# A change to a kernel

A Trainium2 kernel in raw Bass. Each change is traced through the code before it is run; then its result is given, and at the end why.

## The inputs

From the reference program:

~~~python
kernel_name = 'mk_conv_seq_d4_conv_nhwc256_r2_e030a0'
~~~

The reference program's inputs, by name, type and shape:

~~~text
x: float32 [4, 64, 128, 128]
L0_conv_w1: float32 [16, 64]
L0_conv_bn1_gamma: float32 [16]
L0_conv_bn1_beta: float32 [16]
L0_conv_bn1_mean: float32 [16]
L0_conv_bn1_var: float32 [16]
L0_conv_x_min: float32 [16, 4]
L0_conv_x_max: float32 [16, 4]
L0_conv_y_min: float32 [16, 4]
L0_conv_y_max: float32 [16, 4]
L0_conv_bn2_gamma: float32 [64]
L0_conv_bn2_beta: float32 [64]
L0_conv_bn2_mean: float32 [64]
L0_conv_bn2_var: float32 [64]
L1_conv_ln1_w: float32 [4, 64]
L1_conv_ln1_b: float32 [4, 64]
L1_conv_ln2_w: float32 [4, 64]
L1_conv_ln2_b: float32 [4, 64]
L1_conv_w1: float32 [4, 2, 64, 64]
L1_conv_w2: float32 [4, 2, 64, 64]
L1_conv_b1: float32 [4, 2, 64]
L1_conv_b2: float32 [4, 2, 64]
L1_conv_mlp_w1: float32 [4, 64, 256]
L1_conv_mlp_b1: float32 [4, 256]
L1_conv_mlp_w2: float32 [4, 256, 64]
L1_conv_mlp_b2: float32 [4, 64]
L2_conv_w1: float32 [16, 64]
L2_conv_bn1_gamma: float32 [16]
L2_conv_bn1_beta: float32 [16]
L2_conv_bn1_mean: float32 [16]
L2_conv_bn1_var: float32 [16]
L2_conv_x_min: float32 [16, 4]
L2_conv_x_max: float32 [16, 4]
L2_conv_y_min: float32 [16, 4]
L2_conv_y_max: float32 [16, 4]
L2_conv_bn2_gamma: float32 [64]
L2_conv_bn2_beta: float32 [64]
L2_conv_bn2_mean: float32 [64]
L2_conv_bn2_var: float32 [64]
L3_conv_w1: float32 [16, 64]
L3_conv_bn1_gamma: float32 [16]
L3_conv_bn1_beta: float32 [16]
L3_conv_bn1_mean: float32 [16]
L3_conv_bn1_var: float32 [16]
L3_conv_x_min: float32 [16, 4]
L3_conv_x_max: float32 [16, 4]
L3_conv_y_min: float32 [16, 4]
L3_conv_y_max: float32 [16, 4]
L3_conv_bn2_gamma: float32 [64]
L3_conv_bn2_beta: float32 [64]
L3_conv_bn2_mean: float32 [64]
L3_conv_bn2_var: float32 [64]
~~~

## The kernel

This version passes the check below. Parts that the changes do not touch are left out, as marked.

~~~python
from contextlib import ExitStack
import numpy as np
import concourse.bass as bass
from concourse import mybir
F32 = mybir.dt.float32
F16 = mybir.dt.float16
I32 = mybir.dt.int32
ALU = mybir.AluOpType
ACT = mybir.ActivationFunctionType
AX = mybir.AxisListType
P = 128
B, C = 4, 64
NB = 4
K = C // NB
HALF = P // 2
L = 4
# ... lines 17 to 19 left out
THR = 0.01
BANK = 512
UNITS = 4 * B
RING = 8
U_ROWS = HALF // 4
U_CHUNKS = U_ROWS * P // BANK
# ... lines 26 to 57 left out
def chain(eng, sem, count, ins):
    count[0] += 1
    ins.then_inc(sem, 1)
# ... lines 61 to 69 left out
def box_layer(nc, layer, const, w, turns, src, dst, zd, s_par, s_z_out):
    tag = f"box{layer}"
    par_before, z_before = layer * 16 * N_PAR, layer * 16 * UNITS // 4
    with ExitStack() as ctx:
        def sb(name, shape):
            return ctx.enter_context(nc.sbuf_tensor(f"{tag}_{name}", shape, F32))
        def psum(name):
            return ctx.enter_context(nc.psum_tensor(f"{tag}_{name}", [P, BANK], F32))
        def sem(name):
            return ctx.enter_context(nc.semaphore(f"{tag}_{name}"))
# ... lines 80 to 111 left out
        s_f1, s_h1, s_f2, s_pre, s_sum, s_relu = (sem(n) for n in ("f1", "h1", "f2", "pre", "sum", "relu"))
# ... lines 113 to 133 left out
        with nc.Block() as block:
            @block.sync
            def _(sp):
                def load_unit(t):
# ... lines 138 to 140 left out
                    sp.dma_start(xc[0:C, t % RING, :].rearrange("c (p q) -> c p q", q=P),
                                 src["half"](b, 0)[:, j * U_ROWS:(j + 1) * U_ROWS, :]).then_inc(s_unit[t % RING], 16)
# ... lines 143 to 178 left out
            def _(pool):
# ... lines 180 to 187 left out
                def store_unit(t):
                    b, part = divmod(t, UNITS // B)
                    pool.wait_ge((s_z_dve, s_z_act)[t % 2], t // 2 + 1)
                    to = zd[b].rearrange("k (t j r) q -> t j k (r q)", t=UNITS // B, j=2 * U_CHUNKS)[part]
                    pool.dma_start(to, zs[:, t % 4, :]).then_inc(s_z_out[t % 4], 16)
                def make_raw(i, u):
                    if not is_first_group(i):
                        pool.wait_ge(s_taps, i * 3 + u - 2)
                    for axis in range(2):
                        e = edges[:, axis, :, bass.ds((i * 3 + u) * NB, NB)]
                        d = delta[:, axis, None, None, :].broadcast_to([P, 2, NB, P])
                        ins = nc.gpsimd.tensor_tensor(raw[:, u, 2 * axis:2 * axis + 2], d,
                                                      e[:, :, :, None].broadcast_to([P, 2, NB, P]), ALU.add)
                    ins.then_inc(s_raw, 1)
# ... lines 202 to 216 left out
            def _(dve):
                n = [0]
                V = nc.vector
                def make_taps(i, u, part):
# ... lines 221 to 225 left out
                    elif part == 1:
# ... lines 227 to 230 left out
                        V.tensor_tensor(taps[:, u].rearrange("p a n i -> p a (n i)"), r[:, :, 0], r[:, :, 1],
                                        ALU.subtract).then_inc(s_taps, 1)
                dve.wait_ge(s_par1, 16 * 4)
                V.memset(w1bd[:], 0.0)
                V.tensor_scalar(inv1[:], bn1r[:, 1, :], BN1_EPS, None, ALU.add).then_inc(s_var1, 1)
# ... lines 236 to 238 left out
                for h in range(2):
                    V.tensor_tensor(w1bd[h * C:(h + 1) * C, h * K:(h + 1) * K], w1t[h * C:(h + 1) * C, :],
                                    inv1[h * C:(h + 1) * C, :], ALU.mult).then_inc(s_w1, 1)
                dve.wait_ge(s_par_c, 16 * 4)
                V.tensor_scalar(inv1c[:], bn1c[:, 0:1], BN1_EPS, None, ALU.add).then_inc(s_var, 1)
# ... lines 244 to 247 left out
                V.tensor_tensor(bias1[:, 1:2], bn1c[:, 3:4], bias1[:, 0:1], ALU.subtract).then_inc(s_bias1, 1)
                def second_bn():
                    dve.wait_ge(s_par, par_before + 16 * N_PAR)
                    V.tensor_scalar(t2[:, 0, :], bn2[:, 3, :], BN2_EPS, None, ALU.add).then_inc(s_var, 1)
# ... lines 252 to 261 left out
                    V.tensor_tensor(scale2, t2[:, 0, :], t2[:, 2, :], ALU.mult).then_inc(s_bn2, 1)
# ... lines 263 to 280 left out
                def group(i):
                    for l in range(steps(i)):
# ... lines 283 to 288 left out
                        V.tensor_tensor(summed[:, l % 2], pre[:, l % 2], res, ALU.add).then_inc(s_sum, 1)
# ... lines 290 to 294 left out
            def _(act):
# ... lines 296 to 299 left out
                def load_upper(t):
# ... lines 301 to 303 left out
                    act.dma_start(xc[C:P, t % RING, :].rearrange("c (p q) -> c p q", q=P),
                                  src["half"](b, 1)[:, j * U_ROWS:(j + 1) * U_ROWS, :]).then_inc(s_unit[t % RING], 16)
# ... lines 306 to 324 left out
                def second_bn(i, l):
# ... lines 326 to 330 left out
                    for n in range(NB):
                        ins = nc.scalar.activation(pre[:, l % 2, n], banks[2 + l % 3][:, n * P:(n + 1) * P], ACT.Relu,
                                                   bias=affine_k[:, u, 1, n:n + 1], scale=affine_k[:, u, 0, n:n + 1])
                    ins.then_inc(s_pre, 1)
# ... lines 335 to 349 left out
            def _(pe):
# ... lines 351 to 400 left out
def box_rows(nc, layer, const, w, src, dst, zd, s_par, s_z_out):
# ... lines 402 to 404 left out
    with ExitStack() as ctx:
        def sb(name, shape):
            return ctx.enter_context(nc.sbuf_tensor(f"{tag}_{name}", shape, F32))
        def psum(name):
            return ctx.enter_context(nc.psum_tensor(f"{tag}_{name}", [P, BANK], F32))
        def sem(name):
            return ctx.enter_context(nc.semaphore(f"{tag}_{name}"))
# ... lines 412 to 441 left out
        s_f1, s_h1, s_f2, s_pre, s_sum, s_relu = (sem(n) for n in ("f1", "h1", "f2", "pre", "sum", "relu"))
# ... lines 443 to 445 left out
        with nc.Block() as block:
            @block.sync
            def _(sp):
# ... lines 449 to 473 left out
            def _(pool):
# ... lines 475 to 482 left out
                def store_unit(t):
                    b, g = divmod(t, UNITS // B)
                    pool.wait_ge((s_z_dve, s_z_act)[t % 2], t // 2 + 1)
                    to = zd[b].rearrange("k (g j r) q -> g j k (r q)", g=UNITS // B, j=8)[g]
                    pool.dma_start(to, zs[:, t % 4]).then_inc(s_z_out[t % 4], 16)
                def make_raw(k):
                    if k >= 2:
                        pool.wait_ge(s_taps, k - 1)
                    for axis in range(2):
                        e = edges[:, axis, :, k * NB:(k + 1) * NB]
                        d = delta[:, axis, None, None, :].broadcast_to([P, 2, NB, P])
                        ins = nc.gpsimd.tensor_tensor(raw[:, k % 2, 2 * axis:2 * axis + 2], d,
                                                      e[:, :, :, None].broadcast_to([P, 2, NB, P]), ALU.add)
                    ins.then_inc(s_raw, 1)
# ... lines 497 to 506 left out
            def _(dve):
                n = [0]
                V = nc.vector
                def make_taps(k, part):
# ... lines 511 to 514 left out
                    else:
# ... lines 516 to 518 left out
                        V.tensor_tensor(taps[:, k % 3].rearrange("p a n i -> p a (n i)"), r[:, :, 0], r[:, :, 1],
                                        ALU.subtract).then_inc(s_taps, 1)
                dve.wait_ge(s_par1, 16 * 4)
                V.memset(w1bd[:], 0.0)
                V.tensor_scalar(inv1[:], bn1r[:, 1, :], BN1_EPS, None, ALU.add).then_inc(s_var1, 1)
# ... lines 524 to 526 left out
                for h in range(2):
                    V.tensor_tensor(w1bd[h * C:(h + 1) * C, h * K:(h + 1) * K], w1t[h * C:(h + 1) * C, :],
                                    inv1[h * C:(h + 1) * C, :], ALU.mult).then_inc(s_w1, 1)
                dve.wait_ge(s_par_c, 16 * 4)
                V.tensor_scalar(inv1c[:], bn1c[:, 0:1], BN1_EPS, None, ALU.add).then_inc(s_var, 1)
# ... lines 532 to 535 left out
                V.tensor_tensor(bias1[:, 1:2], bn1c[:, 3:4], bias1[:, 0:1], ALU.subtract).then_inc(s_bias1, 1)
                def second_bn():
                    dve.wait_ge(s_par, par_before + 16 * N_PAR)
                    V.tensor_scalar(t2[:, 0, :], bn2[:, 3, :], BN2_EPS, None, ALU.add).then_inc(s_var, 1)
# ... lines 540 to 549 left out
                    V.tensor_tensor(scale2, t2[:, 0, :], t2[:, 2, :], ALU.mult).then_inc(s_bn2, 1)
# ... lines 551 to 574 left out
                for s in range(STEPS):
# ... lines 576 to 578 left out
                    V.tensor_tensor(summed[:, s % 2], pre[:, s % 2], res, ALU.add).then_inc(s_sum, 1)
# ... lines 580 to 583 left out
            def _(act):
# ... lines 585 to 611 left out
                def second_bn(s):
# ... lines 613 to 616 left out
                    for n in range(NB):
                        c = k * NB + n
                        ins = nc.scalar.activation(pre[:, s % 2, n], banks[2 + s % 3][:, n * P:(n + 1) * P], ACT.Relu,
                                                   bias=bias2[:, c:c + 1], scale=scale2[:, c:c + 1])
                    ins.then_inc(s_pre, 1)
# ... lines 622 to 635 left out
            def _(pe):
# ... lines 637 to 693 left out
N_CHUNK = 17
GROUPS = C // 4
HB = 8
BLOCKS = P // HB
SH = 2 * HB
LOADS = 4
# ... lines 700 to 709 stand in the diff
    return n // 2 % L
def fresh(n):
    return n < 0 or layer_of(n) == L - 1
# ... lines 713 to 728 stand in the diff
    return 1 if i == 0 else 4
def first_kw(i):
    return HALF if i == 0 else 4 * (i - 1)
def strip_row(k, u):
    return 112 - SH * k if u else SH * k
def block_row(q):
    return strip_row(q // 4, q // 2 % 2) + q % 2 * HB
def strip_pieces(k, u):
    if not u:
        return [(0, SH * k, SH)]
    return [(0, 113 - SH * k, SH)] if k else [(0, 113, SH - 1), (SH - 1, HALF, 1)]
def has_second(number):
    return 0 <= number < SETS * RUNS
# ... lines 742 to 750 stand in the diff
    if j:
        dve.wait_ge(step, n[0])
    if j == 0:
        ins = V.scalar_tensor_tensor(out=v, in0=total, scalar=-1.0 / (C * C), in1=total, op0=ALU.mult, op1=ALU.mult)
    elif j == 1:
        ins = V.scalar_tensor_tensor(out=v, in0=total_sq, scalar=1.0 / C, in1=v, op0=ALU.mult, op1=ALU.add)
    elif j == 2:
        ins = V.tensor_scalar(v, v, 0.0, LN_EPS, ALU.max, ALU.add)
    elif j == 3:
# ... lines 760 to 771 stand in the diff
    with ExitStack() as ctx:
        def sb(name, shape, dtype=F32):
            return ctx.enter_context(nc.sbuf_tensor(f"a_{name}", shape, dtype))
        def sem(name):
            s = ctx.enter_context(nc.semaphore(f"a_{name}"))
            sems.append(s)
            return s
        def psum(name, cols=BANK):
            return ctx.enter_context(nc.psum_tensor(f"a_{name}", [P, cols], F32))
# ... lines 781 to 783 left out
        bank = [psum(f"bank{i}") for i in range(4)]
# ... lines 785 to 789 left out
        delta = sb("delta", [P, BANK])
        y2, yc = sb("y2", [P, 2, BANK]), sb("yc", [P, 2, BANK])
        sq = sb("sq", [P, SQ, SH, C])
        odd = sb("odd", [P, HB, C])
        upper = sb("upper", [P, C, SH])
        stage = sb("stage", [P, 2, SH, C])
# ... lines 796 to 802 stand in the diff
            sb(n, [P, P]) for n in ("ident", "dft_w", "dft_h", "dft_hi", "idft_e", "idft_o", "sym_e", "sym_o"))
        mix1_fold, mix2 = sb("mix1_fold", [P, L, P]), sb("mix2", [P, L, P])
        mix1_b, mix1_b0 = sb("mix1_b", [P, L]), sb("mix1_b0", [P, L])
        mix2_b = sb("mix2_b", [P, L, 2 * C])
        up_fold, up_b, up_b2 = sb("up_fold", [P, L, HID]), sb("up_b", [P, L, HC]), sb("up_b2", [P, L, HC])
        down, down_b = sb("down", [P, L, HC, C]), sb("down_b", [P, L])
# ... lines 809 to 820 left out
        s_sq, s_sq_read, s_root, s_y, s_fold = (sem(n) for n in ("sq", "sq_read", "root", "y", "fold"))
        s_zero, s_fw, s_g_dve, s_g_act = (sem(n) for n in ("zero", "fw", "g_dve", "g_act"))
        s_fh, s_xf, s_mix1, s_o1, s_mix2, s_o2 = (sem(n) for n in ("fh", "xf", "mix1", "o1", "mix2", "o2"))
        s_mag, s_top, s_masked, s_sym, s_ends = (sem(n) for n in ("mag", "top", "masked", "sym", "ends"))
        s_ih, s_iy = sem("ih"), [sem("iy_dve"), sem("iy_act")]
        s_iw, s_odd, s_even, s_x, s_x_up = (sem(n) for n in ("iw", "odd", "even", "x", "x_up"))
# ... lines 827 to 851 left out
        def parts(n, q, s, inverse, forward, spectrum, backward):
            for u in parts_in(q, s):
                if u < U_FORWARD:
                    if 0 <= n < RUNS:
                        inverse(n, INVERSES // 2 + u)
                elif 0 <= n + 1 < RUNS:
                    if u < U_SPECTRUM:
                        forward(n + 1, u - U_FORWARD)
                    elif u < U_BACKWARD:
                        spectrum(n + 1, u - U_SPECTRUM)
                    elif u < U_NEXT:
                        backward(n + 1, u - U_BACKWARD)
                    else:
                        inverse(n + 1, u - U_NEXT)
        with nc.Block() as block:
            @block.sync
            def _(sp):
                def load_raw(n):
                    if n >= 0:
                        sp.wait_ge(s_iw, INVERSES * n + 1)
# ... lines 872 to 874 left out
                def spill(n, k, u):
                    row = strip_row(k, u)
                    sp.wait_ge(s_res, BLOCKS * n + 4 * k + 2 * u + 2)
# ... lines 878 to 880 left out
                def store_stage(n, k, u):
                    sp.wait_ge(s_stage, 2 * (SETS * fresh_count(n) + k) + u + 1)
                    for a, h, m in strip_pieces(k, u):
                        sp.dma_start(dst[image_of(n + 2)][:, h:h + m], stage[:, u, a:a + m]).then_inc(s_stage_out[u], 16)
                def reload(n, k, u):
                    row = strip_row(k, u)
                    if n >= 1:
                        sp.wait_ge(s_spill[2 * k + u], spilled(k, u, n - 1))
                        if not fresh(n - 1) and has_first(SETS * (n + 1) + k):
                            sp.wait_ge(s_y, 2 * (SETS * (n + 1) + k) + u + 1)
# ... lines 891 to 898 left out
                    sp.dma_start(t[:], const[i]).then_inc(s_const, 16)
                load_raw(-1)
                for n, q in periods():
                    if q == 0 and n >= 0 and n + 2 < RUNS and fresh(n):
                        load_raw(n)
                    if q % 4 == 3 and 0 <= n < RUNS:
# ... lines 905 to 915 stand in the diff
                    if q % 4 == 1:
                        m, k = (n, q // 4 - 1) if q > 1 else (n - 1, SETS - 1)
                        if 0 <= m < RUNS:
                            spill(m, k, 1)
                for k in range(SETS):
                    for u in range(2):
                        sp.wait_ge(s_spill[2 * k + u], spilled(k, u, RUNS - 1))
            @block.gpsimd
            def _(pool):
                G = nc.gpsimd
                def inverse(n, j):
                    pool.wait_ge(s_odd, INVERSES * n + j + 1)
                    pool.wait_ge(s_even, INVERSES * n + j + 1)
                    lo, m = 120 - HB * j, HB if j else HB - 1
                    if j == 0:
                        G.tensor_tensor(x[:, P - 1:P], x[:, P - 1:P], odd[:, HB - 1:HB], ALU.add)
                    G.tensor_tensor(x[:, lo:lo + m], x[:, lo:lo + m], odd[:, 0:m], ALU.subtract).then_inc(s_x_up, 1)
                def other(n, i):
                    pass
                def normalise(i):
                    if i % 4 == 0:
                        pool.wait_ge(s_root, i // 4 - 1 - FIRST_ROOT + 1)
                    if i >= 2:
                        pool.wait_ge(s_tr, i - 1)
                    row, r = block_row(i % BLOCKS), (i // 4 - 1) % SETS
                    r = stat[:, 3, r, 0, i % 4 * HB:(i % 4 + 1) * HB]
                    G.tensor_tensor(rows(y2[:, i % 2]), x[:, row:row + HB], r[:, :, None].broadcast_to([P, HB, C]),
                                    ALU.mult).then_inc(s_y2, 1)
                def next_y(n, k, u):
                    number = SETS * (n + 2) + k
                    pool.wait_ge(s_root, number - 7 - FIRST_ROOT + 1)
                    if n >= 0 and k == 0:
                        pool.wait_ge(s_iw, INVERSES * n + 1)
                    if u and number:
                        pool.wait_ge(s_fold, number)
                    std = stat[:, 3, (number - 7) % SETS, 1, u * SH:(u + 1) * SH][:, None, :]
# ... lines 952 to 978 stand in the diff
                V = nc.vector
                for l in range(L):
                    dve.wait_ge(s_w[l], 16 * N_WLOAD)
                    V.tensor_scalar(mix2[C:P, l, 0:C], mix2[C:P, l, 0:C], -1.0, None, ALU.mult)
                    V.tensor_scalar(mix1[C:P, l, 0:C], mix1[C:P, l, 0:C], -1.0, None, ALU.mult).then_inc(s_wscaled, 1)
                    dve.wait_ge(s_wscaled, 2 * l + 1)
                    V.tensor_scalar(mix1_s[:, l], mix1[:, l], ln1[:, l, 0:1], None, ALU.mult)
                    V.tensor_scalar(up_s[:, l], up[:, l], ln2[:, l, 0:1], None, ALU.mult).then_inc(s_wscaled, 1)
                for l in range(L):
                    dve.wait_ge(s_wfold, l + 1)
                    V.tensor_copy(mix1_fold[:, l], bank[l][:, 0:P])
                    V.tensor_copy(up_fold[:, l], bank[l][:, P:P + HID])
                    V.scalar_tensor_tensor(out=mix1_b0[:, l:l + 1], in0=bank[l][:, P + HID:P + HID + 1], scalar=float(P),
                                           in1=mix1_b[:, l:l + 1], op0=ALU.mult, op1=ALU.add)
                    V.tensor_tensor(up_b2[:, l], bank[l][:, P + HID + 1:P + HID + 1 + HC], up_b[:, l], ALU.add
                                    ).then_inc(s_wready, 1)
                def inverse(n, j):
                    ev, od = rows(bank[2 * (j % 2)]), rows(bank[2 * (j % 2) + 1])
                    here, lo, m = slice(HB * j, HB * j + HB), 120 - HB * j, HB if j else HB - 1
# ... lines 998 to 1000 left out
                    dve.wait_ge(s_iw, INVERSES * n + j + 1)
                    V.tensor_tensor(x[:, here], ev, x[:, here], ALU.add)
                    V.tensor_tensor(x[:, lo:lo + m], ev[:, ::-1][:, 0:m], x[:, lo:lo + m], ALU.add).then_inc(s_even, 1)
                    dve.wait_ge(s_even, INVERSES * n + j + 1)
                    dve.wait_ge(s_odd, INVERSES * n + j + 1)
                    row = slice(HB * j + HB - m, HB * j + HB)
                    V.tensor_tensor(x[:, row], od[:, 0:m][:, ::-1], x[:, row], ALU.add).then_inc(s_x, 1)
                def forward(n, i):
                    if i % 2 == 0:
                        if i == 0:
                            if n:
                                dve.wait_ge(s_iw, INVERSES * n)
                            V.memset(g[0:HALF, 0:KW:KW - 1, 1, :], 0.0)
                            V.memset(g[HALF:P, 0:KW:KW - 1, 0, :], 0.0).then_inc(s_zero, 1)
                            dve.wait_ge(s_zero, 2 * n + 1)
                        dve.wait_ge(s_fw, GROUPS * n + i + 1)
                        copy_spectrum(i, V.tensor_copy, lambda o, a: V.tensor_scalar(o, a, -1.0, None, ALU.mult),
                                      dve, s_step, count).then_inc(s_g_dve, 1)
                def spectrum(n, t):
                    m1, before = y[n % 2], N_CHUNK * n
                    if t == 0:
                        dve.wait_ge(s_g_dve, GROUPS // 2 * (n + 1))
                        dve.wait_ge(s_g_act, GROUPS // 2 * (n + 1))
                        V.memset(g[HALF:HALF + 1, 0:KW:KW - 1, 1, :], 0.0).then_inc(s_zero, 1)
                    j = t - 2
                    if 0 <= j < N_CHUNK:
                        k = chunk(j)
# ... lines 1028 to 1034 stand in the diff
                    if t == 10:
                        dve.wait_ge(s_sym, n + 1)
                        V.tensor_copy(m1[:, :, 0:KW:KW - 1].rearrange("p c k -> p k c"),
                                      bank[1][:, 0:2 * C].rearrange("p (k c) -> p k c", k=2)).then_inc(s_ends, 1)
                    for j in ((t - 3,) if t < N_CHUNK + 1 else (t - 3, t - 2)):
# ... lines 1040 to 1062 stand in the diff
                    if i % 2 == 0:
                        dve.wait_ge(s_ih, GROUPS * n + i + 1)
                        V.tensor_copy(iy[:, :, 4 * i:4 * i + 4], four(bank[i % 4]).rearrange("p c h -> p h c")
                                      ).then_inc(s_iy[0], 1)
                def residual(i):
                    row = block_row(i % BLOCKS)
                    dve.wait_ge(s_back, i + 1)
                    V.tensor_tensor(x[:, row:row + HB], rows(result), x[:, row:row + HB], ALU.add).then_inc(s_res, 1)
                def sum_up(r, kind, u):
                    if kind == 1:
                        n, k = divmod(r + 1, SETS)
                        dve.wait_ge((s_x, s_x_up)[u], INVERSES * n + 2 * k + 2)
                        row = strip_row(k, u)
                        strip = x[:, row:row + SH]
                    else:
                        n, k = divmod(r + 7, SETS)
                        n -= 2
                        if fresh(n):
                            dve.wait_ge(s_stage, 2 * (SETS * fresh_count(n) + k) + u + 1)
                        else:
                            dve.wait_ge(s_res, BLOCKS * n + 4 * k + 2 * u + 2)
                        strip = strip_of(n, k, u)
                    i = squares_before(r, kind, u)
                    V.tensor_reduce(stat[:, 0, r % SETS, kind - 1, u * SH:(u + 1) * SH], strip, AX.X, ALU.add)
                    dve.wait_ge(s_sq, i + 1)
                    V.tensor_reduce(stat[:, 1, r % SETS, kind - 1, u * SH:(u + 1) * SH], sq[:, i % SQ], AX.X, ALU.add
# ... lines 1089 to 1095 stand in the diff
                        dve.wait_ge(s_y, 2 * (r + 3) + 2)
                    for j in range(ROOT_STEPS):
                        root_step(nc, dve, s_step, count, lambda p: stat[:, p, r % SETS, lo:hi, :], j)
# ... lines 1099 to 1122 stand in the diff
                count = [0]
                with nc.allow_non_contiguous_dma("small weights"):
                    act.dma_start(centre, const[CENTRE]).then_inc(s_const, 16)
                    for l in range(L):
                        loads = []
                        for t, n in ((mix1, "w1"), (mix2, "w2")):
                            for i in range(2):
# ... lines 1130 to 1146 left out
                def inverse(n, j):
                    act.wait_ge(s_iw, INVERSES * n + j + 1)
                    act.wait_ge(s_x_up, INVERSES * n + j)
                    A(odd[:].rearrange("p h c -> p (h c)"), bank[2 * (j % 2) + 1][:], ACT.Copy).then_inc(s_odd, 1)
                def forward(n, i):
                    if i % 2 == 1:
# ... lines 1153 to 1155 left out
                        copy_spectrum(i, lambda o, a: A(o, a, ACT.Copy), lambda o, a: A(o, a, ACT.Copy, scale=-1.0),
                                      act, s_act_step, count).then_inc(s_g_act, 1)
                def spectrum(n, t):
                    before, l = N_CHUNK * n, layer_of(n)
                    j = t - 1
                    if 0 <= j < N_CHUNK:
                        cols = chunk(j) * P
                        if j == 0:
                            act.wait_ge(s_wready, l + 1)
                        act.wait_ge(s_mix1, before + j + 1)
                        if j >= 1:
                            act.wait_ge(s_mix2, before + j)
                        first = 0
                        if j == 1:
                            A(o1[:, 0:1], bank[2][:, 0:1], ACT.Relu, bias=mix1_b0[:, l:l + 1])
                            first = 1
                        A(o1[:, first:cols], bank[2][:, first:cols], ACT.Relu, bias=mix1_b[:, l:l + 1]
                          ).then_inc(s_o1, 1)
                    if t < N_CHUNK:
                        cols = chunk(t) * P
                        act.wait_ge(s_fh, before + t + 1)
# ... lines 1177 to 1189 stand in the diff
                        A(iy[:, :, 4 * i:4 * i + 4], four(bank[i % 4]).rearrange("p c h -> p h c"), ACT.Copy
                          ).then_inc(s_iy[1], 1)
                def gelu(i, j):
                    l = layer_of(i // BLOCKS)
                    act.wait_ge(s_up, HC * i + j + 1)
                    if j == 0 and i >= 2:
                        act.wait_ge(s_down, i - 1)
                    A(hidden[:, i % 2, j], wide[:], ACT.Gelu, bias=up_b2[:, l, j:j + 1]).then_inc(s_hid, 1)
                def operand(i):
# ... lines 1199 to 1201 left out
                    A(yc[:, i % 2], turned[:], ACT.Copy).then_inc(s_yc, 1)
                def mlp_delta(i):
                    l = layer_of(i // BLOCKS)
# ... lines 1205 to 1207 left out
                    A(delta[:], result[:], ACT.Identity, bias=down_b[:, l:l + 1]).then_inc(s_delta, 1)
                def square(r, kind, u):
                    if kind == 1:
                        n, k = divmod(r + 1, SETS)
                        act.wait_ge((s_x, s_x_up)[u], INVERSES * n + 2 * k + 2)
                        row = strip_row(k, u)
                        strip = x[:, row:row + SH]
                    else:
                        n, k = divmod(r + 7, SETS)
                        n -= 2
                        if fresh(n):
                            act.wait_ge(s_stage, 2 * (SETS * fresh_count(n) + k) + u + 1)
                        else:
                            act.wait_ge(s_res, BLOCKS * n + 4 * k + 2 * u + 2)
                        strip = strip_of(n, k, u)
                    i = squares_before(r, kind, u)
                    if i >= SQ:
                        act.wait_ge(s_sq_read, i - SQ + 1)
                    A(sq[:, i % SQ], strip, ACT.Square).then_inc(s_sq, 1)
                def fill_stage(n, k, u):
                    number = SETS * (n + 2) + k
                    if k == 0:
                        act.wait_ge(s_raw[n % 2], 16 * LOADS * (fresh_count(n) // 2 + 1))
                    if number:
                        act.wait_ge(s_y, 2 * number - 2 + u + 1)
                    if fresh_count(n) or k:
                        act.wait_ge(s_stage_out[u], staged(k - 1, u, n) if k else 16 * (SETS + u) * fresh_count(n))
                    for a, h, m in strip_pieces(k, u):
# ... lines 1236 to 1270 stand in the diff
                pe.wait_ge(s_const, 16 * 9)
                for l in range(L):
                    pe.wait_ge(s_wscaled, 2 * l + 2)
                    M(bank[l][:, 0:P], centre, mix1_s[:, l], start=True, stop=True)
                    M(bank[l][:, P:P + HID], centre, up_s[:, l], start=True, stop=True)
                    M(bank[l][:, P + HID:P + HID + 1], mix1[0:C, l], ln1[0:C, l, 1:2], start=True, stop=True)
                    for j in range(HC):
                        mm = M(bank[l][:, P + HID + 1 + j:P + HID + 2 + j], up[0:C, l, j * P:(j + 1) * P], ln2[0:C, l, 1:2],
                               start=True, stop=True)
                    mm.then_inc(s_wfold, 1)
                def inverse(n, j):
# ... lines 1282 to 1284 left out
                    elif j >= 2:
                        pe.wait_ge(s_x, INVERSES * n + j - 1)
                    ev, od = bank[2 * (j % 2)], bank[2 * (j % 2) + 1]
                    low = P - HB - HB * j + 1
                    M(ev[:], idft_e[:], iy[:, HB * j:HB * j + HB], start=True, stop=True)
                    if j == 0:
                        M(od[:, (HB - 1) * C:], idft_e[:], iy[:, HALF:HALF + 1], start=True, stop=True)
                    high = min(low + HB, P)
                    M(od[:, 0:(high - low) * C], idft_o[:], iy[:, low:high], start=True, stop=True).then_inc(s_iw, 1)
                def forward(n, i):
# ... lines 1295 to 1303 stand in the diff
                        mm = M(bank[i % 4][:, c * P:(c + 1) * P], y[n % 2][:, 4 * i + c, :], dft_w[:], start=True, stop=True)
# ... lines 1305 to 1317 stand in the diff
                        if j >= 1:
                            pe.wait_ge(s_o2, before + j)
                        for k in range(chunk(j)):
# ... lines 1321 to 1326 stand in the diff
                            pe.wait_ge(s_g_act, GROUPS // 2 * (n + 1))
                            pe.wait_ge(s_zero, 2 * n + 2)
                        else:
                            pe.wait_ge(s_xf, before + t)
                        for k in range(chunk(t)):
                            mm = M(bank[0][:, k * P:(k + 1) * P], g[:, first_kw(t) + k].rearrange("p r c -> p (r c)"),
                                   dft_h[:], start=True, stop=True)
                        mm.then_inc(s_fh, 1)
                    if t == 8:
                        pe.wait_ge(s_masked, before + 2)
                        M(bank[1][:, 0:2 * C], sym_e[:], ends[:, :, 0, :], start=True, stop=False)
                        M(bank[1][:, 0:2 * C], sym_o[:], ends[:, :, 1, :], start=False, stop=True).then_inc(s_sym, 1)
                def backward(n, i):
                    if i == 0:
                        pe.wait_ge(s_masked, N_CHUNK * (n + 1))
# ... lines 1342 to 1344 left out
                    for c in range(4):
                        mm = M(bank[i % 4][:, c * P:(c + 1) * P], y[n % 2][:, 4 * i + c, :], dft_hi[:], start=True, stop=True)
                    mm.then_inc(s_ih, 1)
                def mlp_up(i, j):
                    l = layer_of(i // BLOCKS)
# ... lines 1350 to 1352 left out
                    for half in range(2):
                        cs = slice(half * C, (half + 1) * C)
# ... lines 1355 to 1379 left out
                for n, q in periods():
                    Q = BLOCKS * n + q
# ... lines 1382 to 1408 left out
        return nc.dram_tensor(name, shape, F32, kind="Internal").ap()
# ... lines 1410 to 1440 left out
~~~

## The check

Each version is built for the chip and then run in the instruction-level simulator with its race detector on. The run must end, and the outputs must be finite and agree with the reference within bounds. A version can fail by a data race, a semaphore race, a deadlock, NaN or inf, wrong values, a read of memory that it has not written, or a refusal by the build. The simulator fills memory that was never written with NaN and refuses most reads of bytes that still belong to an earlier tile.

## Change 1, to the kernel above

~~~diff
--- before.py
+++ after.py
@@ -700,10 +700,11 @@
 INVERSES = HALF // HB
 SETS = 4
 RUNS = B * L
-SQ = 2
+SQ = 1
 N_WLOAD = 22
 RSQRT_GUESS = 0x5F3759DF
-ROOT_STEPS = 14
+CUBIC = 3.0 / 8.0
+ROOT_STEPS = 12
 def image_of(n):
     return n // 8 * 2 + n % 2
 def layer_of(n):
@@ -713,16 +714,19 @@
 def fresh_count(n):
     return sum(fresh(m) for m in range(-2, n) if m + 2 < RUNS)
 U_INVERSE, U_FORWARD, U_SPECTRUM, U_BACKWARD, U_NEXT, U_END = 0, 4, 20, 39, 55, 59
+REST_SLOTS = (5, 7, 17, 18)
+FORWARD_SLOT, SPECTRUM_SLOT, BACKWARD_SLOT = 19, 23, 43
+NEXT_SLOTS = (47, 49, 51, 53)
 def parts_before(slot):
-    if slot <= 18:
-        return sum(slot > s for s in (2, 4, 16, 17))
-    if slot <= 22:
-        return U_FORWARD + 4 * (slot - 18)
-    if slot <= 41:
-        return U_SPECTRUM + slot - 22
-    if slot <= 45:
-        return U_BACKWARD + 4 * (slot - 41)
-    return U_NEXT + sum(slot > s for s in (45, 46, 50, 52))
+    if slot <= FORWARD_SLOT:
+        return sum(slot > s for s in REST_SLOTS)
+    if slot <= SPECTRUM_SLOT:
+        return U_FORWARD + 4 * (slot - FORWARD_SLOT)
+    if slot <= BACKWARD_SLOT:
+        return min(U_SPECTRUM + slot - SPECTRUM_SLOT, U_BACKWARD)
+    if slot <= NEXT_SLOTS[0]:
+        return U_BACKWARD + 4 * (slot - BACKWARD_SLOT)
+    return U_NEXT + sum(slot > s for s in NEXT_SLOTS)
 def parts_in(q, s):
     return range(parts_before(4 * q + s), parts_before(4 * q + s + 1))
 def chunk(i):
@@ -742,9 +746,19 @@
 def has_first(number):
     return 0 <= number < SETS * RUNS
 FIRST_ROOT, END_ROOT = -7, SETS * RUNS - 1
-def squares_before(r, kind, u):
-    n = sum(2 * has_second(m + 1) + 2 * has_first(m + 7) for m in range(FIRST_ROOT, r))
-    return n + (u if kind == 1 else 2 * has_second(r + 1) + u)
+def strips_of(r):
+    if (r + 1) % SETS:
+        order = ((1, 0, 3), (2, 0, 2), (1, 1, 1), (2, 1, 0))
+    else:
+        order = ((2, 0, 2), (1, 0, 1), (1, 1, 1), (2, 1, 0))
+    return [(kind, u, lag) for kind, u, lag in order if (has_second(r + 1) if kind == 1 else has_first(r + 7))]
+def strips_at(n, q):
+    r = SETS * n + (q + 2) // 4
+    lag = (1 - q) % 4
+    return [(r, kind, u) for kind, u, at in strips_of(r) if at == lag] if FIRST_ROOT <= r < END_ROOT else []
+def squares_before(r, kind=None, u=None):
+    n = sum(len(strips_of(m)) for m in range(FIRST_ROOT, r))
+    return n if kind is None else n + [(k, v) for k, v, _ in strips_of(r)].index((kind, u))
 def root_step(nc, dve, step, n, view, j):
     V = nc.vector
     total, total_sq, v, r = (view(q) for q in range(4))
@@ -760,12 +774,18 @@
         ins = V.tensor_scalar(r.bitcast(I32), v.bitcast(I32), 1, None, ALU.logical_shift_right)
     elif j == 4:
         ins = V.tensor_scalar(r.bitcast(I32), r.bitcast(I32), -1.0, float(RSQRT_GUESS), ALU.mult, ALU.add)
-    elif j % 3 == 2:
+    elif j in (5, 9):
         ins = V.tensor_tensor(total, r, r, ALU.mult)
-    elif j % 3 == 0:
-        ins = V.scalar_tensor_tensor(out=total, in0=total, scalar=-0.5, in1=v, op0=ALU.mult, op1=ALU.mult)
+    elif j == 6:
+        ins = V.tensor_tensor(total, total, v, ALU.mult)
+    elif j == 7:
+        ins = V.scalar_tensor_tensor(out=total, in0=total, scalar=-10.0 / 3.0, in1=total, op0=ALU.add, op1=ALU.mult)
+    elif j == 8:
+        ins = V.scalar_tensor_tensor(out=r, in0=total, scalar=5.0, in1=r, op0=ALU.add, op1=ALU.mult)
+    elif j == 10:
+        ins = V.scalar_tensor_tensor(out=total, in0=total, scalar=-0.5 * CUBIC ** 3, in1=v, op0=ALU.mult, op1=ALU.mult)
     else:
-        ins = V.scalar_tensor_tensor(out=r, in0=total, scalar=1.5, in1=r, op0=ALU.add, op1=ALU.mult)
+        ins = V.scalar_tensor_tensor(out=r, in0=total, scalar=1.5 * CUBIC, in1=r, op0=ALU.add, op1=ALU.mult)
     n[0] += 1
     return ins.then_inc(step, 1)
 def afno_layers(nc, const, w, src, dst):
@@ -796,7 +816,7 @@
         xf = sb("xf", [P, BANK])
         o1 = sb("o1", [P, BANK])
         o2 = sb("o2", [P, 2, 4, 2, C])
-        mag = sb("mag", [P, 4, 2, C])
+        mag = sb("mag", [P, 2, 4, 2, C])
         ends = sb("ends", [P, 2, 2, C])
         stat = sb("stat", [P, 4, SETS, 2, 2 * SH])
         ident, dft_w, dft_h, dft_hi, idft_e, idft_o, sym_e, sym_o = (
@@ -905,11 +925,12 @@
                         spill(n, q // 4, 0)
                     if q % 4 == 3 and n + 2 < RUNS and fresh(n):
                         store_stage(n, q // 4, 0)
-                    if q % 4 == 0:
-                        m, k = (n, q // 4 - 2) if q >= 8 else (n - 1, q // 4 + 2)
+                    if q % 4 == 3:
+                        m, k = (n, q // 4 - 1) if q >= 4 else (n - 1, SETS - 1)
                         if 0 <= m + 1 < RUNS:
                             for u in range(2):
                                 reload(m + 1, k, u)
+                    if q % 4 == 0:
                         m, k = (n, q // 4 - 1) if q else (n - 1, SETS - 1)
                         if -2 <= m and m + 2 < RUNS and fresh(m):
                             store_stage(m, k, 1)
@@ -952,27 +973,31 @@
                     to = upper[:] if u else y[n % 2][:, :, SH * k:SH * k + SH]
                     G.tensor_tensor(to, strip_of(n, k, u).rearrange("p h c -> p c h"), std.broadcast_to([P, C, SH]),
                                     ALU.mult).then_inc(s_y, 1)
-                def fold(n, k):
+                def fold(n, k, half):
                     number, m = SETS * (n + 2) + k, SH if k else SH - 1
-                    pool.wait_ge(s_y, 2 * number + 2)
                     yn, here = y[n % 2], slice(113 - SH * k, 113 - SH * k + m)
                     mirrored = slice(P - here.start, P - here.stop, -1)
-                    if k == 0:
-                        G.tensor_copy(yn[:, :, HALF:HALF + 1], upper[:, :, SH - 1:SH])
-                    G.tensor_tensor(yn[:, :, here], yn[:, :, mirrored], upper[:, :, 0:m], ALU.subtract)
-                    G.tensor_tensor(yn[:, :, mirrored], yn[:, :, mirrored], upper[:, :, 0:m], ALU.add).then_inc(s_fold, 1)
+                    if half == 0:
+                        pool.wait_ge(s_y, 2 * number + 2)
+                        if k == 0:
+                            G.tensor_copy(yn[:, :, HALF:HALF + 1], upper[:, :, SH - 1:SH])
+                        G.tensor_tensor(yn[:, :, here], yn[:, :, mirrored], upper[:, :, 0:m], ALU.subtract)
+                    else:
+                        G.tensor_tensor(yn[:, :, mirrored], yn[:, :, mirrored], upper[:, :, 0:m], ALU.add
+                                        ).then_inc(s_fold, 1)
                 for n, q in periods():
                     Q = BLOCKS * n + q
-                    if 0 <= Q + 2 < BLOCKS * RUNS:
-                        normalise(Q + 2)
+                    m, k = (n, q // 4 - 1) if q >= 4 else (n - 1, SETS - 1)
+                    comes = -2 <= m and m + 2 < RUNS
                     for s in range(4):
                         parts(n, q, s, inverse, other, other, other)
-                    if q % 4 >= 2:
-                        m, k = (n, q // 4 - 1) if q >= 4 else (n - 1, SETS - 1)
-                        if -2 <= m and m + 2 < RUNS:
-                            next_y(m, k, q % 4 - 2)
+                        if s == 0 and 0 <= Q + 2 < BLOCKS * RUNS:
+                            normalise(Q + 2)
+                        if s in (0, 2) and comes:
+                            if q % 4 == 2:
+                                next_y(m, k, s // 2)
                             if q % 4 == 3:
-                                fold(m, k)
+                                fold(m, k, s // 2)
             @block.vector
             def _(dve):
                 count = [0]
@@ -1028,7 +1053,6 @@
                         dve.wait_ge(s_mix2, before + j + 1)
                         if j >= 2:
                             dve.wait_ge(s_masked, before + j - 1)
-                            dve.wait_ge(s_mag, before + j - 1)
                         V.tensor_tensor(o2[:, j % 2, 0:k].rearrange("p k r c -> p k (r c)"), four(bank[3])[:, 0:k],
                                         mix2_b[:, layer_of(n), None, :].broadcast_to([P, k, P]), ALU.add
                                         ).then_inc(s_o2, 1)
@@ -1040,23 +1064,20 @@
                         if 0 <= j < N_CHUNK:
                             masks(n, j)
                 def masks(n, j):
-                    m1, before = y[n % 2], N_CHUNK * n
-                    k, kw = chunk(j), first_kw(j)
+                    before = N_CHUNK * n
+                    k, kw, lo, top = chunk(j), first_kw(j), 1 if j < 2 else 0, mag[:, j % 2, :, 0]
                     dve.wait_ge(s_mag, before + j + 1)
-                    if j:
-                        dve.wait_ge(s_masked, before + j)
-                    V.tensor_tensor(mag[:, 0:k, 0], mag[:, 0:k, 0], mag[:, 0:k, 1], ALU.max).then_inc(s_top, 1)
+                    V.tensor_tensor(top[:, 0:k], top[:, 0:k], mag[:, j % 2, 0:k, 1], ALU.max).then_inc(s_top, 1)
                     dve.wait_ge(s_top, before + j + 1)
-                    lo = 0
                     if j < 2:
-                        lo = 1
                         ins = V.scalar_tensor_tensor(
-                            out=ends[:, 1 - j], in0=mag[:, 0:1, 0].broadcast_to([P, 2, C]), scalar=THR,
+                            out=ends[:, 1 - j], in0=top[:, 0:1].broadcast_to([P, 2, C]), scalar=THR,
                             in1=o2[:, j % 2, 0], op0=ALU.is_gt, op1=ALU.mult)
                     if j > 0:
-                        for r, col in ((0, kw), (1, HALF + kw)):
+                        for r in range(2):
+                            to = slice(r * HALF + kw + lo, r * HALF + kw + 4)
                             ins = V.scalar_tensor_tensor(
-                                out=m1[:, :, col + lo:col + 4].rearrange("p c k -> p k c"), in0=mag[:, lo:4, 0], scalar=THR,
+                                out=y[n % 2][:, :, to].rearrange("p c k -> p k c"), in0=top[:, lo:4], scalar=THR,
                                 in1=o2[:, j % 2, lo:4, r], op0=ALU.is_gt, op1=ALU.mult)
                     ins.then_inc(s_masked, 1)
                 def backward(n, i):
@@ -1089,7 +1110,7 @@
                                     ).then_inc(s_sq_read, 1)
                 def root(r):
                     lo, hi = 0 if has_second(r + 1) else 1, 2 if has_first(r + 7) else 1
-                    dve.wait_ge(s_sq_read, squares_before(r + 1, 1, 0))
+                    dve.wait_ge(s_sq_read, squares_before(r + 1))
                     if has_second(r - 3):
                         dve.wait_ge(s_y2, 4 * (r - 3) + 4)
                     if has_first(r + 3):
@@ -1099,24 +1120,17 @@
                     dve.wait_ge(s_step, count[0])
                     dve.sem_inc(s_root, 1)
                 for n, q in periods():
-                    Q, r = BLOCKS * n + q, SETS * n + (q + 1) // 4
+                    Q, r = BLOCKS * n + q, SETS * n + q // 4
                     parts(n, q, 0, inverse, forward, spectrum, backward)
                     if 0 <= Q - 2 < BLOCKS * RUNS:
                         residual(Q - 2)
-                    for s in range(1, 4):
+                    parts(n, q, 1, inverse, forward, spectrum, backward)
+                    for strip in strips_at(n, q):
+                        sum_up(*strip)
+                    if q % 4 == 1 and FIRST_ROOT <= r < END_ROOT:
+                        root(r)
+                    for s in range(2, 4):
                         parts(n, q, s, inverse, forward, spectrum, backward)
-                    if q % 4 == 3 and has_second(r + 1):
-                        sum_up(r, 1, 0)
-                    if q % 4 == 0:
-                        if has_second(r + 1):
-                            sum_up(r, 1, 1)
-                        if has_first(r + 7):
-                            sum_up(r, 2, 0)
-                    if q % 4 == 1:
-                        if has_first(r + 7):
-                            sum_up(r, 2, 1)
-                        if has_second(r + 1) or has_first(r + 7):
-                            root(r)
             @block.scalar
             def _(act):
                 A = nc.scalar.activation
@@ -1177,13 +1191,16 @@
                         if t >= 1:
                             act.wait_ge(s_mix1, before + t)
                         A(xf[:, 0:cols], bank[0][:, 0:cols], ACT.Copy).then_inc(s_xf, 1)
-                    j = t - 2
+                def magnitude(n, t):
+                    before, j = N_CHUNK * n, t - 2
                     if 0 <= j < N_CHUNK:
                         k = chunk(j)
                         act.wait_ge(s_o2, before + j + 1)
-                        if j >= 1:
-                            act.wait_ge(s_masked, before + j)
-                        A(mag[:, 0:k], o2[:, j % 2, 0:k], ACT.Abs).then_inc(s_mag, 1)
+                        if j >= 2:
+                            act.wait_ge(s_masked, before + j - 1)
+                        A(mag[:, j % 2, 0:k], o2[:, j % 2, 0:k], ACT.Abs).then_inc(s_mag, 1)
+                def other(n, i):
+                    pass
                 def backward(n, i):
                     if i % 2 == 1:
                         act.wait_ge(s_ih, GROUPS * n + i + 1)
@@ -1236,35 +1253,32 @@
                         ins = A(stage[:, u, a:a + m], y[n % 2][:, :, h:h + m].rearrange("p c h -> p h c"), ACT.Copy)
                     ins.then_inc(s_stage, 1)
                 for n, q in periods():
-                    Q, r = BLOCKS * n + q, SETS * n + (q + 1) // 4
+                    Q = BLOCKS * n + q
                     mlp = 0 <= Q < BLOCKS * RUNS
                     if mlp:
                         gelu(Q, 0)
+                    if q % 4 == 3 and n + 2 < RUNS and fresh(n):
+                        fill_stage(n, q // 4, 0)
                     parts(n, q, 0, inverse, forward, spectrum, backward)
                     if 0 <= Q + 1 < BLOCKS * RUNS:
                         operand(Q + 1)
+                    parts(n, q, 0, other, other, magnitude, other)
+                    for strip in strips_at(n, q):
+                        square(*strip)
                     parts(n, q, 1, inverse, forward, spectrum, backward)
                     if mlp:
                         gelu(Q, 1)
+                    parts(n, q, 1, other, other, magnitude, other)
                     parts(n, q, 2, inverse, forward, spectrum, backward)
                     if 0 <= Q - 1 < BLOCKS * RUNS:
                         mlp_delta(Q - 1)
+                    parts(n, q, 2, other, other, magnitude, other)
                     parts(n, q, 3, inverse, forward, spectrum, backward)
-                    if q % 4 == 3:
-                        if n + 2 < RUNS and fresh(n):
-                            fill_stage(n, q // 4, 0)
-                        if has_second(r + 1):
-                            square(r, 1, 0)
+                    parts(n, q, 3, other, other, magnitude, other)
                     if q % 4 == 0:
-                        if has_second(r + 1):
-                            square(r, 1, 1)
-                        if has_first(r + 7):
-                            square(r, 2, 0)
                         m, k = (n, q // 4 - 1) if q else (n - 1, SETS - 1)
                         if -2 <= m and m + 2 < RUNS and fresh(m):
                             fill_stage(m, k, 1)
-                    if q % 4 == 1 and has_first(r + 7):
-                        square(r, 2, 1)
             @block.tensor
             def _(pe):
                 M = nc.tensor.matmul
@@ -1295,9 +1309,11 @@
                     if i == 0:
                         pe.wait_ge(s_fold, SETS * (n + 1))
                         if n:
-                            pe.wait_ge(s_x, INVERSES * n)
+                            pe.wait_ge(s_x, INVERSES * n - 1)
                         else:
                             pe.wait_ge(s_wready, L)
+                    if i == 2 and n:
+                        pe.wait_ge(s_x, INVERSES * n)
                     if i >= 4:
                         pe.wait_ge((s_g_dve, s_g_act)[i % 2], GROUPS // 2 * n + i // 2 - 1)
                     for c in range(4):
@@ -1305,13 +1321,6 @@
                     mm.then_inc(s_fw, 1)
                 def spectrum(n, t):
                     before, l = N_CHUNK * n, layer_of(n)
-                    j = t - 1
-                    if 0 <= j < N_CHUNK:
-                        pe.wait_ge(s_xf, before + j + 1)
-                        if j >= 1:
-                            pe.wait_ge(s_o1, before + j)
-                        cols = chunk(j) * P
-                        M(bank[2][:, 0:cols], mix1_fold[:, l], xf[:, 0:cols], start=True, stop=True).then_inc(s_mix1, 1)
                     j = t - 2
                     if 0 <= j < N_CHUNK:
                         pe.wait_ge(s_o1, before + j + 1)
@@ -1321,6 +1330,13 @@
                             mm = M(bank[3][:, k * P:(k + 1) * P], o1[:, k * P:(k + 1) * P], mix2[:, l],
                                    start=True, stop=True)
                         mm.then_inc(s_mix2, 1)
+                    j = t - 1
+                    if 0 <= j < N_CHUNK:
+                        pe.wait_ge(s_xf, before + j + 1)
+                        if j >= 1:
+                            pe.wait_ge(s_o1, before + j)
+                        cols = chunk(j) * P
+                        M(bank[2][:, 0:cols], mix1_fold[:, l], xf[:, 0:cols], start=True, stop=True).then_inc(s_mix1, 1)
                     if t < N_CHUNK:
                         if t == 0:
                             pe.wait_ge(s_g_dve, GROUPS // 2 * (n + 1))
~~~

### Trace

1. Hunks in order.
   - `SQ` 2 to 1 shrinks `sq`; `ROOT_STEPS` becomes 12 and `CUBIC` is added.
   - `parts_before` gets new slots for inverse, forward, spectrum and backward.
   - `strips_of`, `strips_at` and `squares_before` give a new order of strip sums (`s_sq`, `s_sq_read`).
   - `root_step` has new arithmetic on `stat`.
   - `mag` gets two slots.
   - SP issues `reload` at `q % 4 == 3`.
   - Pool moves `normalise`, runs both `next_y` halves at `q % 4 == 2` and splits `fold`.
   - DVE drops a `s_mag` wait and a `s_masked` wait, rewrites `masks`, and moves `sum_up` and `root`.
   - ACT splits out `magnitude` and moves `fill_stage` and `square`.
   - PE splits a `s_x` wait in `forward` and swaps mix1 with mix2.

2. Is `squares_before` consistent with `SQ = 1`? ACT and DVE both walk `strips_at`, in the same order. Square i waits `s_sq_read` >= i, and sum i waits `s_sq` >= i+1. With one slot the two engines alternate, and no index is skipped. The numbering closes. Where each engine stands when it reaches a strip is left to step 9.

3. Is the root still a reciprocal square root? With t = r²v, steps 5 to 8 give r' = r(t² - 10t/3 + 5). This is 8/3 of the cubic update r(15 - 10t + 3t²)/8, so the true value is `CUBIC`·r'. Newton on it is r'(1.5C - 0.5C³vr'²), which is what steps 10 and 11 write. A 3.4 % guess drops to about 1e-4 and then to about 1e-8. Steps 0 to 11 are all covered, and `if j: dve.wait_ge(step, n[0])` orders them. The arithmetic closes.

4. Does `parts_before` cover every unit once?
   - Slots 5, 7, 17 and 18 carry inverse 4 to 7.
   - Slots 19 to 22 carry forward, since `parts_before(23)` = 4+16 = 20.
   - Slots 23 to 41 carry the 19 spectrum units and slot 42 none.
   - Slots 43 to 46 carry backward, with `parts_before(47)` = 55.
   - `parts_before(48)` = 56, so inverse(n+1, 0) is at slot 47 (q=11, s=3). `parts_before(49)` = 56 and `parts_before(50)` = 57, so inverse(n+1, 1) is at slot 49, which is q=12, s=1. Inverse 2 is at slot 51 and inverse 3 at slot 53.

   All 59 units appear once.

5. Does the two-slot `mag` lose an order? ACT magnitude j waits `s_masked` >= before+j-1, which means mask j-2 is done, so slot j%2 is free. DVE's rewrite of `o2[j % 2]` waits for the same mask. That mask itself came after `dve.wait_ge(s_mag, before + j + 1)` for its own j, so the dropped `s_mag` wait was implied. The max in `masks` follows `s_mag` j, which follows mask j-2 on that slot, so the dropped `s_masked` wait is covered too.

6. Do the PE changes leave a bank exposed? Forward 0 and 1 use banks 0 and 1, which inverse 6 used; inverse 6 raises `s_x` to 8n-1. Forward 2 uses bank 2 of inverse 7, guarded by `s_x` >= 8n. For the swap, `o1` of t-1 needs mix1 of t-1 and mix2 of t-2, and PE issues mix2 of t-2 first at step t. Mix2 of t-2 needs `o1` of t-2, from ACT's preceding step. No cycle arises here.

7. Is the split `fold` sound? Half 0 reads `mirrored` and writes `here`; half 1 then rewrites `mirrored` from `upper`. Only half 1 raises `s_fold`. Every operand keeps its own partition, so each Q7 core touches only its own 16 partitions, and the Trainium skill's warning on GPSIMD, about reading partitions that another core wrote, does not arise here; the version before the change, which passes, also issues these two instructions with no wait between them. Upper `next_y` waits `s_fold` >= number before it overwrites `upper`.

8. Does the moved `next_y` and `reload` chain run? For k=0, `root(4n+1)` is at q=5, `next_y` at q=6 and `reload` at q=7, which waits for `s_y`. This order holds forward. Part of `reload` is left out, so its remaining waits are not judged. `fill_stage(n, k, 0)` at q=4k+3 precedes that period's `square` of kind 2, and the upper half is filled at q%4 == 0 before its square at q%4 == 1.

9. Is every kind 1 square placed after the inverses that it waits for? `square(r, 1, u)` waits `(s_x, s_x_up)[u]` >= 8n'+2k+2, where n',k = divmod(r+1, 4).
   - r=4n: k=1 needs inverse 3 (slot 53, q=13); the first strip comes at q=14. Closed.
   - r=4n+1: k=2 needs inverse 5 (slot 7, q=1); lag 3 is q=2. Closed.
   - r=4n+2: k=3 needs inverse 7 (slot 18, q=4); lag 3 is q=6. Closed.
   - r=4n+3: k=0 of image n+1 needs inverse 1 (slot 49, q=12, s=1). The special order has `(1, 0, 1), (1, 1, 1)`. Lag 1 with r = 4n + (12+2)//4 gives q=12, the same period.

10. Within q=12, which comes first on each engine? On DVE, `parts(n, q, 1, ...)` stands before `sum_up(*strip)`, so inverse 1 is issued first. On ACT the order is `parts(n, q, 0, ...)`, `operand`, magnitude of s=0, `square(*strip)`, and only then `parts(n, q, 1, ...)`. ACT's own inverse(n+1, 1) is thus behind the square.

11. Does that square depend on that inverse? Take n=-1, q=12, so r=-1 and `has_second(0)` is true. The square executes `act.wait_ge(s_x, 0 + 0 + 2)`. `s_x` rises only in DVE `inverse`, once per j; the value 2 needs j=1. Before that increment DVE executes `dve.wait_ge(s_odd, INVERSES * n + j + 1)`, which is `s_odd` >= 2. `s_odd` is raised only by ACT's `inverse`: j=0 at slot 47 gives 1, and j=1 at slot 49 gives 2.

12. Can anything break the loop? ACT's queue is strict FIFO by the Trainium skill's PSUM page, so the copy behind the blocked square cannot run. Pool cannot help: its inverse also waits `s_odd` and does not raise it. The previous version put kind 1 lower squares after `parts(..., 3, ...)`. The body of `periods()` is left out, but period 12 of n=-1 holds inverse(0, 1) itself, so leaving it out would lose that unit; n=0 would repeat the pattern in any case.

13. Weighing: the arithmetic, the `mag` slots, the bank guards and the folds show no fault in the printed lines. The closed loop is certain on every schedule. ACT's first-set square waits for `s_x` = 2, DVE's inverse 1 waits for `s_odd` = 2, and the ACT copy that raises it sits behind the square. The forecast is a deadlock in the run-up to image 0, before any output is complete.

Verdict before the run: it deadlocks (chance of passing: 4 in 100).

### Result

The version deadlocked.

~~~text
DeadlockException: Deadlock detected!
simulate(): machine quiescent with 34 timeline(s) still parked — deadlock:
  core 0 I-12502: parked on SemWait { wait: SyncWait { sync_type: semaphore, id: 206, ant_name: Some("a_x"), wait_mode: sem_ge_imm, wait_value: Some(2), wait_reg: None }, receive_overhead_ns: 4 }
  core 0 I-20154: parked on SemWait { wait: SyncWait { sync_type: semaphore, id: 206, ant_name: Some("a_x"), wait_mode: sem_ge_imm, wait_value: Some(2), wait_reg: None }, receive_overhead_ns: 29 }
  core 0 I-2136: parked on SemWait { wait: SyncWait { sync_type: semaphore, id: 177, ant_name: Some("a_stage"), wait_mode: sem_ge_imm, wait_value: Some(14), wait_reg: None }, receive_overhead_ns: 0 }
  core 0 I-2904: parked on SemWait { wait: SyncWait { sync_type: semaphore, id: 204, ant_name: Some("a_odd"), wait_mode: sem_ge_imm, wait_value: Some(2), wait_reg: None }, receive_overhead_ns: 8 }
[cut]
~~~

## Trying a fix

Steps 10 and 11 found it. The two `a_x` waits for 2 match ACT's square and, likely, PE's inverse 3; `a_odd` at 2 matches inverse 1 on DVE or Pool, and `a_stage` at 14 SP's `store_stage(-1, 2, 1)`. The message is cut after four.

~~~diff
--- before.py
+++ after.py
@@ -1264,7 +1264,7 @@
                         operand(Q + 1)
                     parts(n, q, 0, other, other, magnitude, other)
+                    parts(n, q, 1, inverse, forward, spectrum, backward)
                     for strip in strips_at(n, q):
                         square(*strip)
-                    parts(n, q, 1, inverse, forward, spectrum, backward)
                     if mlp:
                         gelu(Q, 1)
~~~

ACT now issues inverse 1's copy before the squares, matching DVE, where `parts(n, q, 1, ...)` precedes `sum_up`. Square numbering is unchanged and no buffer grows. At slot 41 DVE's last mask needs that slot's magnitude, but q=10 holds no strip, so no new loop forms there. The remaining risk is a race or value fault behind left-out waits that the early deadlock hid. Chance of passing: 80 in 100.

The patched version passed the check.

The run confirms that moving ACT's squares behind `parts(n, q, 1, ...)` ends the deadlock in the simulator; the patched version was not run on a chip. The patch cures the fault. It gives up the square's place ahead of the ACT units of slot 4q+1, magnitude apart, in every period with a strip, and keeps the rest of the change. The try's reading of PE's inverse 3 stays likely, since the message names no engine.

## Why change 1 failed

The deciding rule is from the code: an engine's stream must not wait for a value that its own later instruction makes possible. Before the change, inverse(n+1, 1) sat at slot 46, which is q=11, s=2, and the lower square followed part 3 of that period. The Trainium skill's PSUM page calls ScalarE's queue strict FIFO, so a chip would hang too (not run).

The trace in hindsight. The forecast was right. Steps 9 to 11 decided it, and they hold. Step 8 left part of `reload` unjudged, and step 12 relied on the unseen body of `periods()`; the message confirms that the wait was reached. The arithmetic, `mag`, PE and fold changes of steps 2 to 8 also stand in the patched version, so the result leaves no failure there under the simulator.

To carry over. When work moves to other slots of a software pipeline, place each wait and the unit that feeds it at its exact sub-slot on every engine, and check that no engine waits ahead of its own contribution.
